# Rescheduling the carry-tail steps, the tail stores and the expert-row gathers across the engines of the two edge passes

A Trainium2 kernel in raw Bass, reviewed for correctness before it was run.

## The reference

~~~python
import numpy as np
import jax
import jax.numpy as jnp
def _softmax(x, axis=-1):
    return jax.nn.softmax(x, axis=axis)
def _gelu(x):
    return jax.nn.gelu(x, approximate=True)
def _silu(x):
    return jax.nn.silu(x)
def _sigmoid(x):
    return jax.nn.sigmoid(x)
def _layernorm(x, axis=-1, eps=1e-05):
    m = jnp.mean(x, axis=axis, keepdims=True)
    v = jnp.var(x, axis=axis, keepdims=True)
    return (x - m) / jnp.sqrt(v + eps)
def _scatter_add(tgt, idx, src, axis=0):
    return tgt.at[idx].add(src)
def _segment_sum(src, seg, n):
    return jax.ops.segment_sum(src, seg, n)
kernel_name = 'mk_gps_d1_gnn_r8_370fe0'
def setup_inputs(seed: int=0):
    np.random.seed(seed)
    _w = jnp.asarray
    def _rec_inputs():
        import jax
        import jax.numpy as jnp
        _gk = jax.random.key(seed)
        x = -0.0006008 + 1.001 * jax.random.normal(jax.random.fold_in(_gk, 1), (6250, 256), jnp.float32)
        _s = jax.random.randint(jax.random.fold_in(_gk, 2), (50000,), 0, 6250, jnp.int32)
        _d = jax.random.randint(jax.random.fold_in(_gk, 3), (50000,), 0, 6250, jnp.int32)
        _loop = jnp.arange(6250, dtype=jnp.int32)
        src = jnp.concatenate([_s, _d, _loop])
        dst = jnp.concatenate([_d, _s, _loop])
        _o = jnp.argsort(dst, stable=True)
        src = src[_o]
        dst = dst[_o]
        return (x, src, dst)
    x, src, dst = _rec_inputs()
    def _L0_gnn_setup():
        import jax, jax.numpy as jnp
        import numpy as np
        N_NODES = 1250
        N_RAND_EDGES = 40000
        IN_DIM = 256
        HIDDEN = 64
        HEADS = 8
        OUT_DIM = 256
        NEG_SLOPE = 0.2
        def gat_conv(x, W, attn_l, attn_r, src, dst, n_nodes):
            H, D = attn_l.shape
            feat = (x @ W).reshape(n_nodes, H, D)
            el = jnp.einsum('nhd,hd->nh', feat, attn_l)
            er = jnp.einsum('nhd,hd->nh', feat, attn_r)
            e = jax.nn.leaky_relu(el[src] + er[dst], NEG_SLOPE)
            m = jax.ops.segment_max(e, dst, num_segments=n_nodes)
            ex = jnp.exp(e - m[dst])
            denom = jax.ops.segment_sum(ex, dst, num_segments=n_nodes)
            alpha = ex / denom[dst]
            out = jax.ops.segment_sum(alpha[:, :, None] * feat[src], dst, num_segments=n_nodes)
            return out.reshape(n_nodes, H * D)
        key = jax.random.key(seed)
        ks = jax.random.split(key, 9)
        h = jax.random.normal(ks[0], (N_NODES, IN_DIM), dtype=jnp.float32)
        src = jnp.concatenate([jax.random.randint(ks[1], (N_RAND_EDGES,), 0, N_NODES, dtype=jnp.int32), jnp.arange(N_NODES, dtype=jnp.int32)])
        dst = jnp.concatenate([jax.random.randint(ks[2], (N_RAND_EDGES,), 0, N_NODES, dtype=jnp.int32), jnp.arange(N_NODES, dtype=jnp.int32)])
        def glorot(k, shape):
            fan = shape[0] + shape[-1]
            s = jnp.sqrt(2.0 / fan).astype(jnp.float32)
            return jax.random.normal(k, shape, dtype=jnp.float32) * s
        W1 = glorot(ks[3], (IN_DIM, HEADS * HIDDEN))
        attn_l1 = glorot(ks[4], (HEADS, HIDDEN))
        attn_r1 = glorot(ks[5], (HEADS, HIDDEN))
        W2 = glorot(ks[6], (HEADS * HIDDEN, OUT_DIM))
        attn_l2 = glorot(ks[7], (1, OUT_DIM))
        attn_r2 = glorot(ks[8], (1, OUT_DIM))
        return {'h': h, 'W1': W1, 'attn_l1': attn_l1, 'attn_r1': attn_r1, 'W2': W2, 'attn_l2': attn_l2, 'attn_r2': attn_r2, 'src': src, 'dst': dst}
    _L0_gnn_all = _L0_gnn_setup()
    _L0_gnn_in = {k: v for k, v in _L0_gnn_all.items() if k in ('W1', 'attn_l1', 'attn_r1', 'W2', 'attn_l2', 'attn_r2')}
    del _L0_gnn_all
    def _L0_mix_setup():
        import jax, jax.numpy as jnp
        import numpy as np
        NUM_HEADS = 8
        key = jax.random.key(seed)
        ks = jax.random.split(key, 5)
        B, N, C = (8, 2048, 256)
        x = jax.random.normal(ks[0], (B, N, C), dtype=jnp.float32)
        Wq = jax.random.normal(ks[1], (C, C), dtype=jnp.float32) * 0.02
        Wkv = jax.random.normal(ks[2], (2 * C, C), dtype=jnp.float32) * 0.02
        Wproj = jax.random.normal(ks[3], (C, C), dtype=jnp.float32) * 0.02
        bproj = jnp.zeros((C,), dtype=jnp.float32)
        return {'x': x, 'Wq': Wq, 'Wkv': Wkv, 'Wproj': Wproj, 'bproj': bproj}
    _L0_mix_all = _L0_mix_setup()
    _L0_mix_in = {k: v for k, v in _L0_mix_all.items() if k in ('Wq', 'Wkv', 'Wproj', 'bproj')}
    del _L0_mix_all
    def _L0_ffn_setup():
        import jax, jax.numpy as jnp
        import numpy as np
        BN_EPS = 0.001
        def _bn(h, g, b, m, v):
            return g * (h - m) * jax.lax.rsqrt(v + BN_EPS) + b
        key = jax.random.key(seed)
        ks = jax.random.split(key, 8)
        B, F, Df = (256, 64, 256)
        E, H, D = (8, 256, 256)
        s1 = 1.0 / np.sqrt(Df)
        s2 = 1.0 / np.sqrt(H)
        return {'x': jax.random.normal(ks[0], (B, F, Df), jnp.float32), 'Wr': jax.random.normal(ks[1], (Df, E), jnp.float32) * s1, 'br': jnp.zeros((E,), jnp.float32), 'W1': jax.random.normal(ks[2], (E, Df, H), jnp.float32) * s1, 'b1': jnp.zeros((E, H), jnp.float32), 'g1': jnp.ones((E, H), jnp.float32), 'be1': jnp.zeros((E, H), jnp.float32), 'm1': jnp.zeros((E, H), jnp.float32), 'v1': jnp.ones((E, H), jnp.float32), 'W2': jax.random.normal(ks[3], (E, H, H), jnp.float32) * s2, 'b2': jnp.zeros((E, H), jnp.float32), 'g2': jnp.ones((E, H), jnp.float32), 'be2': jnp.zeros((E, H), jnp.float32), 'm2': jnp.zeros((E, H), jnp.float32), 'v2': jnp.ones((E, H), jnp.float32), 'Wo': jax.random.normal(ks[4], (E, H, D), jnp.float32) * s2, 'bo': jnp.zeros((E, D), jnp.float32)}
    _L0_ffn_all = _L0_ffn_setup()
    _L0_ffn_in = {k: v for k, v in _L0_ffn_all.items() if k in ('Wr', 'br', 'W1', 'b1', 'g1', 'be1', 'm1', 'v1', 'W2', 'b2', 'g2', 'be2', 'm2', 'v2', 'Wo', 'bo')}
    del _L0_ffn_all
    return {'x': x, 'src': src, 'dst': dst, 'L0_gnn_W1': _L0_gnn_in['W1'], 'L0_gnn_attn_l1': _L0_gnn_in['attn_l1'], 'L0_gnn_attn_r1': _L0_gnn_in['attn_r1'], 'L0_gnn_W2': _L0_gnn_in['W2'], 'L0_gnn_attn_l2': _L0_gnn_in['attn_l2'], 'L0_gnn_attn_r2': _L0_gnn_in['attn_r2'], 'L0_mix_Wq': _L0_mix_in['Wq'], 'L0_mix_Wkv': _L0_mix_in['Wkv'], 'L0_mix_Wproj': _L0_mix_in['Wproj'], 'L0_mix_bproj': _L0_mix_in['bproj'], 'L0_ffn_Wr': _L0_ffn_in['Wr'], 'L0_ffn_br': _L0_ffn_in['br'], 'L0_ffn_W1': _L0_ffn_in['W1'], 'L0_ffn_b1': _L0_ffn_in['b1'], 'L0_ffn_g1': _L0_ffn_in['g1'], 'L0_ffn_be1': _L0_ffn_in['be1'], 'L0_ffn_m1': _L0_ffn_in['m1'], 'L0_ffn_v1': _L0_ffn_in['v1'], 'L0_ffn_W2': _L0_ffn_in['W2'], 'L0_ffn_b2': _L0_ffn_in['b2'], 'L0_ffn_g2': _L0_ffn_in['g2'], 'L0_ffn_be2': _L0_ffn_in['be2'], 'L0_ffn_m2': _L0_ffn_in['m2'], 'L0_ffn_v2': _L0_ffn_in['v2'], 'L0_ffn_Wo': _L0_ffn_in['Wo'], 'L0_ffn_bo': _L0_ffn_in['bo']}
def reference(x, src, dst, L0_gnn_W1, L0_gnn_attn_l1, L0_gnn_attn_r1, L0_gnn_W2, L0_gnn_attn_l2, L0_gnn_attn_r2, L0_mix_Wq, L0_mix_Wkv, L0_mix_Wproj, L0_mix_bproj, L0_ffn_Wr, L0_ffn_br, L0_ffn_W1, L0_ffn_b1, L0_ffn_g1, L0_ffn_be1, L0_ffn_m1, L0_ffn_v1, L0_ffn_W2, L0_ffn_b2, L0_ffn_g2, L0_ffn_be2, L0_ffn_m2, L0_ffn_v2, L0_ffn_Wo, L0_ffn_bo):
    import jax
    import jax.numpy as jnp
    def _L0_gnn_ref(h, W1, attn_l1, attn_r1, W2, attn_l2, attn_r2, src, dst):
        import jax, jax.numpy as jnp
        import numpy as np
        N_NODES = 1250
        N_RAND_EDGES = 40000
        IN_DIM = 256
        HIDDEN = 64
        HEADS = 8
        OUT_DIM = 256
        NEG_SLOPE = 0.2
        def gat_conv(x, W, attn_l, attn_r, src, dst, n_nodes):
            H, D = attn_l.shape
            feat = (x @ W).reshape(n_nodes, H, D)
            el = jnp.einsum('nhd,hd->nh', feat, attn_l)
            er = jnp.einsum('nhd,hd->nh', feat, attn_r)
            e = jax.nn.leaky_relu(el[src] + er[dst], NEG_SLOPE)
            m = jax.ops.segment_max(e, dst, num_segments=n_nodes)
            ex = jnp.exp(e - m[dst])
            denom = jax.ops.segment_sum(ex, dst, num_segments=n_nodes)
            alpha = ex / denom[dst]
            out = jax.ops.segment_sum(alpha[:, :, None] * feat[src], dst, num_segments=n_nodes)
            return out.reshape(n_nodes, H * D)
        n = h.shape[0]
        x = gat_conv(h, W1, attn_l1, attn_r1, src, dst, n)
        x = jax.nn.elu(x)
        out = gat_conv(x, W2, attn_l2, attn_r2, src, dst, n)
        return out
    def _L0_mix_ref(x, Wq, Wkv, Wproj, bproj):
        import jax, jax.numpy as jnp
        import numpy as np
        NUM_HEADS = 8
        B, N, C = x.shape
        h = NUM_HEADS
        d = C // h
        q = jnp.einsum('bnc,oc->bno', x, Wq).reshape(B, N, h, d).transpose(0, 2, 1, 3)
        kv = jnp.einsum('bnc,oc->bno', x, Wkv).reshape(B, N, 2, h, d)
        k = kv[:, :, 0].transpose(0, 2, 1, 3)
        v = kv[:, :, 1].transpose(0, 2, 1, 3)
        q = jax.nn.elu(q) + 1.0
        k = jax.nn.elu(k) + 1.0
        k_sum = k.sum(axis=2)
        D_inv = 1.0 / jnp.maximum(jnp.einsum('bhnd,bhd->bhn', q, k_sum), 1e-06)
        context = jnp.einsum('bhnd,bhne->bhde', k, v)
        attn = jnp.einsum('bhnd,bhde->bhne', q, context) * D_inv[..., None]
        out = attn.transpose(0, 2, 1, 3).reshape(B, N, C)
        out = jnp.einsum('bnc,oc->bno', out, Wproj) + bproj
        return out
    def _L0_ffn_ref(x, Wr, br, W1, b1, g1, be1, m1, v1, W2, b2, g2, be2, m2, v2, Wo, bo):
        import jax, jax.numpy as jnp
        import numpy as np
        BN_EPS = 0.001
        def _bn(h, g, b, m, v):
            return g * (h - m) * jax.lax.rsqrt(v + BN_EPS) + b
        feat = jnp.mean(x, axis=0)
        w = jax.nn.softmax(feat @ Wr + br, axis=-1)
        h = jnp.einsum('bfd,edh->bfeh', x, W1) + b1
        h = jax.nn.relu(_bn(h, g1, be1, m1, v1))
        h = jnp.einsum('bfeh,ehk->bfek', h, W2) + b2
        h = jax.nn.relu(_bn(h, g2, be2, m2, v2))
        y = jnp.einsum('bfeh,ehd->bfed', h, Wo) + bo
        return jnp.einsum('bfed,fe->bfd', y, w)
    xn = _layernorm(x, axis=-1)
    x = x + _L0_gnn_ref(xn, L0_gnn_W1, L0_gnn_attn_l1, L0_gnn_attn_r1, L0_gnn_W2, L0_gnn_attn_l2, L0_gnn_attn_r2, src, dst) + _L0_mix_ref(xn[None], L0_mix_Wq, L0_mix_Wkv, L0_mix_Wproj, L0_mix_bproj)[0]
    x = x + _L0_ffn_ref(_layernorm(x, axis=-1)[None], L0_ffn_Wr, L0_ffn_br, L0_ffn_W1, L0_ffn_b1, L0_ffn_g1, L0_ffn_be1, L0_ffn_m1, L0_ffn_v1, L0_ffn_W2, L0_ffn_b2, L0_ffn_g2, L0_ffn_be2, L0_ffn_m2, L0_ffn_v2, L0_ffn_Wo, L0_ffn_bo)[0]
    return x
_drawn_inputs = setup_inputs
def setup_inputs(seed=0):
    import zlib
    import numpy as np
    out = dict(_drawn_inputs(seed))
    spreads = {'L0_mix_bproj': (0.0, 0.1),
     'L0_ffn_br': (0.0, 0.1),
     'L0_ffn_b1': (0.0, 0.321),
     'L0_ffn_g1': (1.0, 0.2),
     'L0_ffn_be1': (0.0, 0.332),
     'L0_ffn_m1': (0.0, 0.325),
     'L0_ffn_v1': (1.0, 0.6),
     'L0_ffn_b2': (0.0, 0.1),
     'L0_ffn_g2': (1.0, 0.2),
     'L0_ffn_be2': (0.0, 0.1),
     'L0_ffn_m2': (0.0, 0.1),
     'L0_ffn_v2': (1.0, 0.559),
     'L0_ffn_bo': (0.0, 0.1)}
    factors = {'L0_gnn_attn_r1': 3.377,
     'L0_gnn_attn_l2': 3.061,
     'L0_gnn_attn_r2': 8.0,
     'L0_mix_Wq': 8.0,
     'L0_mix_Wkv': 8.0,
     'L0_mix_Wproj': 8.0}
    for name, (base, spread) in spreads.items():
        noise = np.random.default_rng([zlib.crc32(name.encode()), seed]).standard_normal(out[name].shape)
        drawn = base * np.exp(spread * noise) if base else spread * noise
        out[name] = jnp.asarray(drawn.astype(out[name].dtype))
    for name, factor in factors.items():
        out[name] = (out[name] * factor).astype(out[name].dtype)
    return out
~~~

## The kernel before

This version passed the check below.

Parts that the change does not touch are left out, as marked.

~~~python
import concourse.bass as bass
from concourse import mybir
from contextlib import ExitStack
F32 = mybir.dt.float32
BF16 = mybir.dt.bfloat16
F32R = mybir.dt.float32r
I32 = mybir.dt.int32
ALU = mybir.AluOpType
ACT = mybir.ActivationFunctionType
AX = mybir.AxisListType
P = 128
NODES = 6250
D = 256
BK = 112
NB = 56
NP = NB * BK
EDGES = 106250
G = 15
T = NB * G
Q = 14
PB = NB // Q
J = T // Q
CAP = P * J
KB = NB // Q
GN = KB * BK
TR = P + 1
NROW = 1 + Q * TR
E = 8
HEADS = 8
MH = D // HEADS
BIG = 1.0e30
ROUND = 12582912.0
NONE = 4.0e6
CW = 2 * (P + 1)
HALVES = [(0, 8), (8, 15)]
LENGTH = [c1 - c0 for c0, c1 in HALVES]
GB = 7
XB = NB // GB
# ... lines 39 to 65 left out
class Steps:
# ... lines 67 to 77 left out
    def end(self):
        assert self.n == self.per, (self.n, self.per)
def broad(ap, n):
    return ap.unsqueeze(len(ap.shape)).to_broadcast([*ap.shape, n])
class Scope:
# ... lines 83 to 93 left out
    def sb(self, name, shape, dt=F32):
        return self.stack.enter_context(self.nc.sbuf_tensor(f"{self.tag}_{name}", shape, dt))
    def ps(self, name, shape, dt=F32):
        return self.stack.enter_context(self.nc.psum_tensor(f"{self.tag}_{name}", shape, dt))
    def sem(self, name):
        self.held.append(self.nc.alloc_semaphore(f"{self.tag}_{name}"))
# ... lines 100 to 104 left out
def node_pass(nc, a, k):
    with Scope(nc, "na") as s:
# ... lines 107 to 148 left out
        def _(sp):
# ... lines 150 to 158 left out
            for pad, flat in ((k.dst_pad, a["dst"].rearrange("p t -> (p t)")), (k.src_pad, a["src"].rearrange("p t -> (p t)"))):
                sp.dma_start(pad[CAP:CAP + Q * CAP], flat).then_inc(pad_out, 16)
                sp.dma_start(pad[0:CAP], flat[0:CAP]).then_inc(pad_out, 16)
                sp.dma_start(pad[CAP + Q * CAP:2 * CAP + Q * CAP], flat[0:CAP]).then_inc(pad_out, 16)
            sp.wait_ge(blanked, 1)
            starts = a["starts"].rearrange("(p c t) h -> p c (t h)", p=P, c=GB)
# ... lines 165 to 167 left out
            def keep_turned(n, b, use):
                wait_apart(sp, nc.sync, xt_ready, n + 1, passed_sp)
                sp.dma_start(k.turned[:, bass.ds(n * 2 * BK, 2 * BK)], xt[:, b, :, :].rearrange("p m v -> p (m v)")
                             ).then_inc(xt_out[b], 16)
# ... lines 172 to 176 left out
        @block.gpsimd
        def _(pool):
            nc.gpsimd.iota(io_i[:, :], [[1, P]], base=0, channel_multiplier=0).then_inc(iota_made, 1)
            nc.gpsimd.iota(iop_i[:, :], [[0, 1]], base=0, channel_multiplier=1).then_inc(iota_made, 1)
            nc.gpsimd.memset(blank[:, :], 0.0).then_inc(blanked, 1)
        @block.vector
        def _(dve):
# ... lines 184 to 226 left out
            def norm(n, b):
                wait(dve, t_ready, n - 1)
                nc.vector.tensor_scalar(xn[:, b, :], x[:, bass.ds(n, 1), :].rearrange("p a d -> p (a d)"),
                                        mv[:, bass.ds(n, 1), 0:1].rearrange("p a d -> p (a d)"),
                                        rstd[:, bass.ds(n, 1)], ALU.subtract, ALU.mult).then_inc(xn_ready, 1)
            norm(0, 0)
            def vec(n, b, use):
# ... lines 234 to 250 left out
        def _(act):
            act.wait_ge(mv_ready, 1)
            nc.scalar.activation(sd[:, :], rstd[:, :], ACT.Sqrt).then_inc(rstd_ready, 1)
            def turned(n, b, use):
                act.wait_ge(t_ready, n + 1)
                wait(act, f_ready, n - 1)
                wait(act, xt_out[b], use * 16)
                nc.scalar.copy(xt[:, b, :, :], p_t[b][:, 0:2 * BK].rearrange("p (m v) -> p m v", m=2)).then_inc(xt_ready, 1)
            turned(0, 0, 0)
            def sca(n, b, use):
# ... lines 261 to 266 left out
                act.wait_ge(lr_copied, n + 1)
                act.dma_start(a["table1"][bass.ds(n * BK, BK), :], frow[:, b, :]).then_inc(row_out[b], 16)
            sweep(act, sca)
            act.dma_start(a["er1"].rearrange("(n p) h -> p n h", p=BK), k.er[:, :, :]).then_inc(er_out, 16)
# ... lines 271 to 274 left out
        def _(pe):
            def transposes(n, b):
                pe.wait_ge(xn_ready, n + 1)
                wait(pe, xt_ready, n - 1)
                for m in range(2):
                    last = nc.tensor.transpose(p_t[b][:, m * BK:(m + 1) * BK], xn[:, b, m * P:(m + 1) * P], k.ident[0:BK, 0:BK])
                last.then_inc(t_ready, 1)
            def products(n, b):
                pe.wait_ge(xt_ready, n + 1)
# ... lines 284 to 307 left out
            nc.tensor.matmul(p_h, zero[:, 0:NB], zero[:, 0:BK], start=False, stop=True,
                             skip_group_check=True).then_inc(acc_ready, 1)
def scatter_starts(nc, k, pool, starts, width, ready, done):
    for n in range(NB):
        wait(pool, ready, n + 1 if ready else 0)
        nc.gpsimd.indirect_dma_start(
            out=starts, out_offset=bass.IndirectOffsetOnAxis(ap=k.index[:, 0, n:n + 1], axis=0),
            in_=k.er[:, n, 0:width], in_offset=None, bounds_check=P * T - 1, oob_is_err=False).then_inc(done, 16)
def index_pass(nc, a, k):
    with Scope(nc, "at") as s:
# ... lines 318 to 384 left out
        QB = [(i * 4, min(i * 4 + 4, Q)) for i in range(4)]
        def take(eng, i, pad, done):
            for q in range(Q):
                first = eng.value_load(par[0:1, i, q:q + 1], min_val=0, max_val=(Q + 1) * CAP)
                for j, edges in enumerate(pad):
                    eng.dma_start(took[:, 2 * j + i, q, :],
                                  edges[bass.ds(first, CAP)].rearrange("(p j) -> p j", p=P)).then_inc(done, 16)
        @block.sync
        def _(sp):
# ... lines 394 to 396 left out
        @block.gpsimd
        def _(pool):
            nc.gpsimd.iota(at_i[:, :], [[1, J]], base=0, channel_multiplier=J).then_inc(iota_made, 1)
            pool.wait_ge(index_ready, 1)
            scatter_starts(nc, k, pool, a["starts"], 8, None, scattered)
            pool.wait_ge(piece_ready, 1)
            nc.gpsimd.indirect_dma_start(out=k.ali_dst[:, :], out_offset=None, in_=k.dst_pad.unsqueeze(1),
                                         in_offset=bass.IndirectOffsetOnAxis(ap=ali_i[:, 0:1], axis=0)).then_inc(piece_in, 16)
            pool.wait_ge(piece_in, 16)
            pool.wait_ge(scattered, 16 * NB)
        @block.scalar
        def _(act):
# ... lines 409 to 412 left out
        def _(dve):
            c = Steps(dve, step)
            V = nc.vector
# ... lines 416 to 669 left out
class Mixing:
    HALF = NB // 2
    def __init__(self, nc, a, k, s, tails, stored):
        self.nc, self.a, self.k, self.tails = nc, a, k, tails
        self.wkv = s.sb("wkv", [P, 2, 512])
# ... lines 675 to 718 left out
    def load_query(self, sp, t):
# ... lines 720 to 722 left out
        sp.dma_start(self.x[:, t % 2, :], self.a["x"][t * BK:(t + 1) * BK, :]).then_inc(self.x_in[t % 2], 16)
    def sync(self, sp, n, half):
        t = self.tiles(n)[half]
        if n < self.HALF:
# ... lines 727 to 875 left out
    def turn_back(self, pe, t):
# ... lines 877 to 880 left out
        last.then_inc(self.turned, 1)
    def output(self, pe, t):
        nc = self.nc
        pe.wait_ge(self.att_kept, t + 1)
# ... lines 885 to 889 left out
    def tensor(self, pe):
        tails = self.tails
        for n in range(NB):
            t0, t1 = self.tiles(n)
            q = n // PB - 1 if n % PB == 0 and n else None
            q1 = n // PB - 1 if n % PB == 1 and n > PB else None
            if n < self.HALF:
                self.project(pe, t0)
                if q is not None:
                    tails.tensor_turn(pe, q)
                    tails.tensor_back(pe, q)
                if q1 is not None:
                    tails.tensor_spread(pe, q1)
                self.context(pe, t0)
                self.project(pe, t1)
                if q is not None:
                    tails.tensor_sum(pe, q)
                self.context(pe, t1)
            else:
                self.weigh(pe, t0)
                if q is not None:
                    tails.tensor_turn(pe, q)
                self.turn_back(pe, t0)
                if q1 is not None:
                    tails.tensor_spread(pe, q1)
                self.output(pe, t0)
                if q is not None:
                    tails.tensor_back(pe, q)
                self.weigh(pe, t1)
                self.turn_back(pe, t1)
                self.output(pe, t1)
                if q is not None:
                    tails.tensor_sum(pe, q)
        tails.tensor_turn(pe, Q - 1)
        tails.tensor_back(pe, Q - 1)
        tails.tensor_sum(pe, Q - 1)
    def sync_start(self, sp, n):
        pass
    def pool(self, pool, n):
        pass
    def pool_last(self, pool):
        pass
    def vector_last(self, dve):
        self.tails.vector_scan(dve, Q - 1)
        self.tails.vector_shift(dve, Q - 1)
        self.tails.vector_scale(dve, Q - 1)
        self.tails.vector_join(dve, Q - 1)
    def scalar_first(self, act):
        pass
    def scalar_last(self, act):
        self.tails.scalar_exp(act, Q - 1)
class Tails:
    def __init__(self, nc, a, k, L, s, sums):
        self.nc, self.k, self.L, self.tails = nc, k, L, sums
        H, R, W = L.heads, L.row, L.width
        self.fin = s.sb("fin", [P, R])
        self.chain = s.sb("chain", [H, 2, P])
# ... lines 947 to 974 left out
    def tensor_turn(self, pe, q):
        L = self.L
# ... lines 977 to 987 left out
    def tensor_back(self, pe, q):
        H = self.L.heads
# ... lines 990 to 1009 left out
    def vector_scale(self, dve, q):
        nc, L = self.nc, self.L
        W, H = L.width, L.heads
# ... lines 1013 to 1016 left out
    def tensor_sum(self, pe, q):
        nc, L = self.nc, self.L
        W, H = L.width, L.heads
# ... lines 1020 to 1023 left out
    def vector_join(self, dve, q):
        nc, L = self.nc, self.L
        W, H = L.width, L.heads
        c = Steps(dve, self.step)
        c.base, c.n = q * 6, 1
        wait(dve, self.out, 16 * (2 * q + 2) if q else 0)
        c(nc.vector.tensor_tensor(self.tl[:, 0:W].rearrange("p (h e) -> p h e", h=H),
                                  self.cb[:, 0:W].rearrange("p (h e) -> p h e", h=H), broad(self.ss[:, 1, :], L.dim), ALU.mult))
# ... lines 1032 to 1040 left out
    def tensor_spread(self, pe, q):
        nc, L = self.nc, self.L
        pe.wait_ge(self.ready, q + 1)
        R = L.row
        if R > 512:
            nc.tensor.matmul(self.p_w[:, 0:512], self.sel[:, :], self.cr[:, 0:512], start=True, stop=True)
            last = nc.tensor.matmul(self.p_x[:, self.at_c:self.at_c + R - 512], self.sel[:, :], self.cr[:, 512:R],
                                    start=True, stop=True)
        else:
            last = nc.tensor.matmul(self.p_w[:, 0:R], self.sel[:, :], self.cr[:, :], start=True, stop=True)
        last.then_inc(self.spread, 1)
    def scalar_carry(self, act, q):
        nc, W = self.nc, self.L.width
        act.wait_ge(self.spread, q + 1)
        act.wait_ge(self.ready, q + 1)
        if self.L.row > 512:
            nc.scalar.copy(self.cb[:, 0:512], self.p_w[:, 0:512])
            last = nc.scalar.copy(self.cb[:, 512:self.L.row], self.p_x[:, self.at_c:self.at_c + self.L.row - 512])
        else:
            last = nc.scalar.copy(self.cb[:, :], self.p_w[:, 0:self.L.row])
        last.then_inc(self.cb_ready, 1)
    def vector(self, dve, n, j):
        q = n // PB - 1
        if q < 0:
            return
        at = n % PB * G + j
        if at == 5:
            self.vector_scan(dve, q)
        if at == 10:
            self.vector_shift(dve, q)
        if at == 13:
            self.vector_scale(dve, q)
        if at == G + 3:
            self.vector_join(dve, q)
    def scalar(self, act, n, j):
        q = n // PB - 1
        if q < 0:
            return
        at = n % PB * G + j
        if at == 11:
            self.scalar_exp(act, q)
        if at == G + 11 and q < Q - 1:
            self.scalar_carry(act, q)
    def sync_none(self, sp):
        sp.wait_ge(self.none_set, 1)
        sp.dma_start(self.tails[0:1, :], self.none[:, :]).then_inc(self.out, 16)
        sp.dma_start(self.tails[TR:TR + 1, :], self.none[:, :]).then_inc(self.out, 16)
    def sync_out(self, sp, q):
        sp.wait_ge(self.ready, q + 1)
        sp.wait_ge(self.out, 16 * (2 * q + 2))
        sp.dma_start(self.tails[1 + q * TR:1 + q * TR + P, :], self.tl[:, :]).then_inc(self.out, 16)
        if q < Q - 1:
            sp.dma_start(self.tails[(q + 2) * TR:(q + 2) * TR + 1, :], self.cr[P - 1:P, :]).then_inc(self.out, 16)
    def outs(self, q):
        return 16 * (2 + 2 * (q + 1) - (1 if q == Q - 1 else 0))
def edge_pass(nc, a, k, L, work_of):
    H, W, R, dim, AH = L.heads, L.width, L.row, L.dim, L.act_heads
    table, er_table, starts, EW, sums, tails_out = ((a["table1"], a["er1"], a["starts"], 8, a["sums1"], k.tails1) if L is L1 else
                                                    (a["table2"], a["er2"], k.starts2, 1, a["sums2"], k.tails2))
    G1 = G + 1
    with Scope(nc, "e" + L.name[1]) as s:
        er = s.sb("er", [P, T, EW])
        er0 = s.sb("er0", [P, Q, 8])
        er_ali = s.sb("er_ali", [Q, 8])
        ali_in, ali_out = s.sem("ali_in"), s.sem("ali_out")
        B = L.buffers
        rows = s.sb("rows", [P, B, G, L.table])
        ring = s.sb("ring", [P, 2, 8, R])
        z = s.sb("z", [P, H, G])
        eext = s.sb("eext", [P, H, G1])
        rflat = s.sb("rflat", [P, H * G1 + 1])
        rext = rflat[:, 0:H * G1].rearrange("p (h j) -> p h j", h=H)
        kext = s.sb("kext", [P, H, G1])
        fext = s.sb("fext", [P, H, G1])
        mext = s.sb("mext", [P, 2, H, G1])
        d = s.sb("d", [P, H, G1])
        wr = s.sb("wr", [P, 2, H, G1])
        dext = s.sb("dext", [P, 2, H, G1])
        er_in, er0_in, step, er_ready = s.sem("er_in"), s.sem("er0_in"), s.sem("step"), s.sem("er_ready")
        head_step = s.sem("head_step")
        rows_in = s.sems("rows_in", B)
        d_ready, wr_ready = s.sem("d_ready"), s.sem("wr_ready")
        scaled, summed = s.sem("scaled"), s.sem("summed")
        dm_ready, den_ready = s.sems("dm_ready"), s.sem("den_ready")
        stored = s.sems("stored")
        tails = Tails(nc, a, k, L, s, tails_out)
        work = work_of(nc, a, k, s, tails, stored)
        block = s.block()
        final = ring[:, 1, LENGTH[1] - 1, :]
        @block.sync
        def _(sp):
            sp.wait_ge(ali_out, 16)
            sp.dma_start(er[:, :, :].rearrange("p (q j) h -> p q (j h)", q=Q), starts.rearrange("(q p j) h -> p q (j h)", p=P, q=Q)).then_inc(er_in, 16)
            out = sums.rearrange("(q p j) r -> q p j r", p=P, q=Q)
            work.sync_first(sp)
            tails.sync_none(sp)
            for n in range(NB):
                work.sync_start(sp, n)
                for i, (c0, c1) in enumerate(HALVES):
                    if i == 0 and n % PB == 1 and n > PB:
                        tails.sync_out(sp, n // PB - 1)
                    work.sync(sp, n, i)
                    sp.wait_ge(summed, n * G + c1)
                    sp.wait_ge(dm_ready[i], n + 1)
                    sp.dma_start(out[n // PB, :, n % PB * G + c0:n % PB * G + c1, :], ring[:, i, 0:c1 - c0, :]).then_inc(stored[i], 16)
            work.sync_last(sp)
            sp.wait_ge(tails.out, tails.outs(Q - 1))
            sp.wait_ge(stored[0], 16 * NB)
            sp.wait_ge(stored[1], 16 * NB)
        @block.gpsimd
        def _(pool):
            nc.gpsimd.indirect_dma_start(out=er_ali[:, :], out_offset=None, in_=er_table,
                                         in_offset=bass.IndirectOffsetOnAxis(ap=k.ali_dst[:, 0:1], axis=0)).then_inc(ali_in, 16)
            pool.wait_ge(ali_in, 16)
            nc.gpsimd.indirect_dma_start(
                out=starts, out_offset=bass.IndirectOffsetOnAxis(ap=k.ali_row[:, 0:1], axis=0),
                in_=er_ali[:, 0:EW], in_offset=None, bounds_check=P * T - 1, oob_is_err=False).then_inc(ali_out, 16)
            for q in range(Q):
                nc.gpsimd.indirect_dma_start(out=er0[:, q, :], out_offset=None, in_=er_table,
                                             in_offset=bass.IndirectOffsetOnAxis(ap=k.dst0[:, q:q + 1], axis=0)
                                             ).then_inc(er0_in, 16)
            for n in range(NB):
                for g in range(G):
                    wait(pool, summed, (n - B) * G + g + 1)
                    nc.gpsimd.indirect_dma_start(out=rows[:, n % B, g, :], out_offset=None, in_=table,
                                                 in_offset=bass.IndirectOffsetOnAxis(ap=k.src[:, n * G + g:n * G + g + 1], axis=0)
                                                 ).then_inc(rows_in[n % B], 16)
                work.pool(pool, n)
            work.pool_last(pool)
        @block.vector
        def _(dve):
            c = Steps(dve, step)
            work.vector_first(dve)
            tails.vector_first(dve, c)
            c(nc.vector.memset(ring[:, :, :, :], 0.0))
            c(nc.vector.memset(mext[:, 1, :, G:G1], -BIG))
            c(nc.vector.memset(dext[:, 1, :, G:G1], 0.0))
            c(nc.vector.memset(rflat[:, :], -BIG))
            c(nc.vector.memset(kext[:, :, 0:1], 0.0))
            c(nc.vector.memset(kext[:, :, 1:2], 1.0))
            dve.wait_ge(er_in, 16)
            dve.wait_ge(er0_in, 16 * Q)
            c.done()
            c(nc.vector.tensor_copy(er[:, :, 0:H].rearrange("p (q j) h -> p q j h", q=Q)[:, :, 0, :], er0[:, :, 0:H]))
            c.done()
            for h in range(H):
# ... lines 1187 to 1193 left out
            def head(n):
                b = n % 2
                dve.wait_ge(rows_in[n % B], (n // B + 1) * 16 * G)
                ch(nc.vector.tensor_tensor(z[:, :, :], rows[:, n % B, :, W:W + H].rearrange("p j h -> p h j"),
                                           er[:, n * G:(n + 1) * G, 0:H].rearrange("p j h -> p h j"), ALU.add))
                ch(nc.vector.tensor_copy(eext[:, :, 0:1], mext[:, 1 - b, :, G:G1]))
# ... lines 1200 to 1216 left out
            for n in range(NB):
                b, rb = n % 2, n % B
                dve.wait_ge(wr_ready, n + 1)
                if AH < H:
                    v = rows[:, rb, :, AH * dim:W].rearrange("p j (h e) -> p j h e", h=H - AH)
                    c(nc.vector.tensor_tensor(v, v, broad(wr[:, b, AH:H, 1:G1].rearrange("p h j -> p j h"), dim), ALU.mult))
                wait(dve, stored[0], n * 16)
                wait(dve, summed, n * G)
                wait(dve, den_ready, n)
# ... lines 1226 to 1232 left out
                dve.wait_ge(scaled, n * G + 1)
                nc.vector.tensor_tensor(ring[:, 0, 0, 0:W], ring[:, 0, 0, 0:W], rows[:, rb, 0, 0:W], ALU.add).then_inc(summed, 1)
                c.done()
                nc.vector.tensor_tensor_scan(dext[:, b, :, :].rearrange(flat), kext[:, :, :].rearrange(flat),
                                             wr[:, b, :, :].rearrange(flat), 0.0, ALU.mult, ALU.add).then_inc(den_ready, 1)
                for i, (c0, c1) in enumerate(HALVES):
                    if i == 1:
                        wait(dve, stored[1], n * 16)
                    for j in range(max(c0, 1), c1):
                        if j == L.ahead and n < NB - 1:
# ... lines 1243 to 1245 left out
                        if j == G - 1 and n:
                            wait(dve, tails.kept, n // PB)
                        prev = ring[:, i, j - c0 - 1, 0:W] if j > c0 else ring[:, 1 - i, LENGTH[1 - i] - 1, 0:W]
                        dve.wait_ge(scaled, n * G + (j + 1))
                        dve.wait_ge(summed, n * G + j)
                        nc.vector.scalar_tensor_tensor(ring[:, i, j - c0, 0:W], prev, kext[:, 0, j + 1:j + 2],
                                                       rows[:, rb, j, 0:W], ALU.mult, ALU.add).then_inc(summed, 1)
            work.vector_last(dve)
        @block.scalar
        def _(act):
            work.scalar_first(act)
            act.wait_ge(er_ready, 1)
            for n in range(NB):
# ... lines 1259 to 1265 left out
                for i, (c0, c1) in enumerate(HALVES):
# ... lines 1267 to 1274 left out
                    act.wait_ge(den_ready, n + 1)
                    wait(act, stored[i], n * 16)
                    nc.scalar.copy(ring[:, i, 0:c1 - c0, W:W + H], dext[:, b, :, 1 + c0:1 + c1].rearrange("p h j -> p j h"))
                    nc.scalar.copy(ring[:, i, 0:c1 - c0, L.max:R],
# ... lines 1279 to 1287 left out
def hidden_pass(nc, a, k):
    L = L1
    with Scope(nc, "hi") as s:
# ... lines 1291 to 1320 left out
        @block.gpsimd
        def _(pool):
            def scatter(n):
                pool.wait_ge(er_kept, n + 1)
                nc.gpsimd.indirect_dma_start(
                    out=k.starts2, out_offset=bass.IndirectOffsetOnAxis(ap=k.index[:, 0, n:n + 1], axis=0),
                    in_=k.er[:, n, 0:1], in_offset=None, bounds_check=P * T - 1, oob_is_err=False).then_inc(scattered, 16)
            for n in range(NB):
                b = n % (2 * KB)
                wait(pool, agg_ready, n - 2 * KB + 1)
                for i, (at, src) in enumerate([(1, a["sums1"]), (2, k.tails1)]):
                    nc.gpsimd.indirect_dma_start(out=rows[:, b, i, :], out_offset=None, in_=src,
                                                 in_offset=bass.IndirectOffsetOnAxis(ap=k.index[:, at, n:n + 1], axis=0)
                                                 ).then_inc(rows_in[b], 16)
                if n >= 2 * KB:
                    scatter(n - 2 * KB)
            for n in range(NB - 2 * KB, NB):
                scatter(n)
            pool.wait_ge(scattered, 16 * NB)
        @block.vector
        def _(dve):
# ... lines 1342 to 1351 left out
            def shares(g):
# ... lines 1353 to 1355 left out
                for i in range(KB):
                    dve.wait_ge(rows_in[gb * KB + i], g // 2 * 32 + 32)
                c1(nc.vector.tensor_tensor(m[:, :, :], at[:, :, 0, L.max:L.row], at[:, :, 1, L.max:L.row], ALU.max))
                c1.done()
# ... lines 1360 to 1375 left out
            def elu(n, b):
                dve.wait_ge(ex_ready, n + 1)
                wait(dve, t_ready, n - 1)
                nc.vector.scalar_tensor_tensor(hid[:, b, :], ex[:, b, :], -1.0, pos[:, b, :], ALU.add,
                                               ALU.add).then_inc(hid_ready, 1)
# ... lines 1381 to 1399 left out
        def _(act):
# ... lines 1401 to 1404 left out
            def turned(n, b):
                act.wait_ge(t_ready, n + 1)
                wait(act, f_ready, n - 1)
                nc.scalar.copy(ht[:, b, :, :].rearrange("p k v -> p (k v)"), p_t[b][:, 0:4 * BK]).then_inc(ht_ready, 1)
            def out(n, b):
                act.wait_ge(f_ready, n + 1)
                wait(act, row_out[b], n // 2 * 16)
                nc.scalar.copy(frow[:, b, :], p_f[b][0:BK, 0:L2.table]).then_inc(row_copied, 1)
                nc.scalar.copy(k.er[:, n, :], p_f[b][0:BK, D + 8:D + 16]).then_inc(er_kept, 1)
                act.wait_ge(row_copied, n + 1)
# ... lines 1415 to 1438 left out
        def _(pe):
# ... lines 1440 to 1447 left out
            for n in range(NB):
# ... lines 1449 to 1451 left out
                for kt in range(4):
                    last = nc.tensor.transpose(p_t[b][:, kt * BK:(kt + 1) * BK], hid[:, b, kt * P:(kt + 1) * P],
                                               k.ident[0:BK, 0:BK])
                last.then_inc(t_ready, 1)
                if n:
                    product(n - 1, 1 - b)
            product(NB - 1, 1)
class Experts:
    LAST = (Q + 2) * PB
    def __init__(self, nc, a, k, s, tails, stored):
        self.nc, self.a, self.k, self.tails, self.stored = nc, a, k, tails, stored
        R = L2.row
# ... lines 1464 to 1515 left out
    def at(self, f, e, mt):
        return (f * E + e) * 2 + mt
    def valid(self, f):
        return 0 <= f < Q
    def sync_first(self, sp):
        a = self.a
        for i in range(4):
            sp.dma_start(self.wf1[:, 2 * i:2 * i + 2, :, :],
                         a["f1"][2 * i:2 * i + 2, :, :].rearrange("e (k p) n -> p e k n", p=P)).then_inc(self.f1_in[i], 16)
            if i == 0:
                for j, name in enumerate(("b1", "g1", "be1", "m1", "v1", "b2", "g2", "be2", "m2", "v2")):
                    sp.dma_start(self.bn[:, j, :], a[name].rearrange("p e k -> p (e k)")).then_inc(self.bn_in, 16)
                sp.dma_start(self.wr[:, :, :], a["wr"].rearrange("(k p) n -> p k n", p=P)).then_inc(self.wr_in, 16)
# ... lines 1529 to 1537 left out
    def load_rest(self, sp, g):
        wait(sp, self.y_out, 16 * (g - 2))
        row = sp.value_load(self.k.block[0:1, 1, g:g + 1], min_val=0, max_val=NP - GN)
        sp.dma_start(self.y[:, g % 3, :, :], self.a["res"][bass.ds(row, GN), :].rearrange("(n p) d -> p n d", p=BK)
                     ).then_inc(self.res_in[g % 3], 16)
    def store(self, sp, f):
        sp.wait_ge(self.y_added, 2 * E * (f + 1))
        sp.wait_ge(self.bias_added, 2 * (f + 1))
        row = sp.value_load(self.k.block[0:1, 1, f:f + 1], min_val=0, max_val=NP - GN)
        sp.wait_ge(self.y_out, 16 * f) if f else None
        sp.dma_start(self.a["out"][bass.ds(row, GN), :].rearrange("(n p) d -> p n d", p=BK),
                     self.y[:, f % 3, :, :]).then_inc(self.y_out, 16)
    def sync(self, sp, n, half):
        r, kq = n // PB, n % PB
        if kq == 1 and half == 0 and self.valid(r - 3):
            self.store(sp, r - 3)
        if kq == 1 and half == 1 and self.valid(r - 1):
            self.load_rest(sp, r - 1)
    def sync_last(self, sp):
        for n in range(NB, self.LAST + 3):
            if n == NB + 1:
                self.tails.sync_out(sp, Q - 1)
            self.sync(sp, n, 0)
            self.sync(sp, n, 1)
        sp.wait_ge(self.y_out, 16 * Q)
    def gather(self, pool, g):
        nc = self.nc
        pool.wait_ge(self.stored[0], 16 * PB * (g + 1))
        pool.wait_ge(self.stored[1], 16 * PB * (g + 1))
        pool.wait_ge(self.tails.out, self.tails.outs(g))
        wait(pool, self.t_ready, 2 * g)
        if g == 0:
            pool.wait_ge(self.ordered, 1)
        for i in range(KB):
            for j, src in enumerate((self.a["sums2"][0:(g + 1) * CAP, :], self.k.tails2[0:1 + (g + 1) * TR, :])):
                nc.gpsimd.indirect_dma_start(out=self.rows[:, i, j, :], out_offset=None, in_=src,
                                             in_offset=bass.IndirectOffsetOnAxis(
                                                 ap=self.index[:, 1 + j, g * KB + i:g * KB + i + 1], axis=0)
                                             ).then_inc(self.rows_in[i], 16)
    def pool(self, pool, n):
        if n % PB == 2 and n >= PB:
            self.gather(pool, n // PB - 1)
    def pool_last(self, pool):
        self.gather(pool, Q - 1)
    def vector_first(self, dve):
        nc, k, bn, scale, shift = self.nc, self.k, self.bn, self.scale, self.shift
        c = Steps(dve, self.first_step)
        nc.vector.memset(self.bo[:, :, :], 0.0).then_inc(self.bo_set, 1)
        for q in range(Q):
            first = dve.value_load(k.block[0:1, 0, q:q + 1], min_val=0, max_val=NB - KB)
            c(nc.vector.tensor_copy(self.index[:, :, q * KB:(q + 1) * KB], k.index[:, :, bass.ds(first, KB)]))
            c(nc.vector.tensor_copy(self.has[:, q * KB:(q + 1) * KB], k.has[:, bass.ds(first, KB)]))
        dve.wait_ge(self.bn_in, 160)
        for i in range(2):
            last = nc.vector.tensor_scalar(shift[:, i, :], bn[:, 5 * i + 4, :], 1e-3, None, ALU.add)
        last.then_inc(self.bn_asked, 1)
        dve.wait_ge(self.bn_done, 1)
        c(nc.vector.reciprocal(scale[:, :, :], scale[:, :, :]))
        c.done()
        nc.vector.sem_inc(self.ordered)
        for i in range(2):
            c(nc.vector.tensor_tensor(scale[:, i, :], scale[:, i, :], bn[:, 5 * i + 1, :], ALU.mult))
# ... lines 1600 to 1632 left out
    def below(self, dve, g):
        nc, L = self.nc, L2
        for i in range(KB):
            dve.wait_ge(self.rows_in[i], 32 * (g + 1))
        c = self.join_steps(dve, g, 0)
        c(nc.vector.tensor_tensor(self.m[:, :], self.rows[:, :, 0, L.max], self.rows[:, :, 1, L.max], ALU.max))
# ... lines 1639 to 1655 left out
    def join(self, dve, g, i):
# ... lines 1657 to 1664 left out
        c.done()
        nc.vector.tensor_tensor(y, rows[:, i, 1, 0:D], y, ALU.add).then_inc(self.joined, 1)
        dve.wait_ge(self.joined, KB * g + i + 1)
        c(nc.vector.bn_stats(self.stats[:, i, :], y))
# ... lines 1669 to 1685 left out
    def gates(self, dve, g):
# ... lines 1687 to 1696 left out
        nc.vector.tensor_tensor(self.lg[:, :, :], self.lg[:, :, :], broad(self.top[:, :], E), ALU.subtract
                                ).then_inc(self.lg_ready, 1)
    def gate_shares(self, dve, g):
        nc = self.nc
# ... lines 1701 to 1760 left out
    def turned(self, act, g, bank):
        act.wait_ge(self.t_ready, 2 * g + bank + 1)
        wait(act, self.gate_ready, g)
        wait(act, self.a_filled, self.at(g, 0, 0))
# ... lines 1765 to 1769 left out
    def scalar(self, act, n, j):
        nc, r, kq = self.nc, n // PB, n % PB
        f, g = r - 2, r - 1
        if self.valid(f):
# ... lines 1774 to 1777 left out
            if kq == 0 and j == 7:
                act.wait_ge(self.lg_ready, f + 1)
                wait(act, self.w_ready, f)
                nc.scalar.activation(self.lge[:, :, :], self.lg[:, :, :], ACT.Exp).then_inc(self.lge_ready, 1)
# ... lines 1782 to 1839 left out
    def turn(self, pe, g):
# ... lines 1841 to 1843 left out
        for i in range(KB):
# ... lines 1845 to 1851 left out
            if i % 2:
                last.then_inc(self.t_ready, 1)
    def gate(self, pe, g):
        nc = self.nc
# ... lines 1856 to 1870 left out
        nc, k = self.nc, self.k
        pe.wait_ge(self.w_ready, f + 1)
        pe.wait_ge(self.tails.cb_ready, min(f + 2, Q - 1))
        pe.wait_ge(self.tails.ready, min(f + 2, Q))
        nc.tensor.transpose(self.p_u[0][0:KB * E, 0:BK],
                            self.w[:, :, :].rearrange("p i e -> p (i e)"), k.ident[0:BK, 0:BK]).then_inc(self.w_turned, 1)
    def tensor(self, pe):
        tails = self.tails
        for r in range(Q + 3):
            f, g, o, q = r - 2, r - 1, r - 3, r - 1
            on = self.valid(f)
            for e in range(E):
                if e == 7 and self.valid(g):
                    self.turn(pe, g)
                if on and e < E - 1:
                    self.first_layer(pe, f, e + 1)
                if e == 0 and self.valid(q):
                    tails.tensor_turn(pe, q)
                if e == 3 and 0 <= q < Q - 1:
                    tails.tensor_spread(pe, q)
                if e == 4 and on:
                    self.turn_weights(pe, f)
                if e == 5 and on:
                    self.bias(pe, f)
                if on:
                    self.second_layer(pe, f, e)
                if e == 0 and self.valid(q):
                    tails.tensor_back(pe, q)
                if e == 7 and self.valid(g):
                    pe.wait_ge(self.xt_ready, 2 * (g + 1))
                    if g == 0:
                        for i in range(4):
                            pe.wait_ge(self.f1_in[i], 16)
                    self.first_layer(pe, g, 0)
                if e == 0 and self.valid(o):
                    self.outputs(pe, o, E - 1)
                if e > 0 and on:
                    self.outputs(pe, f, e - 1)
                if e == 1 and self.valid(q):
                    if on:
                        pe.wait_ge(self.lg_ready, f + 1)
                    tails.tensor_sum(pe, q)
                if e == 7 and self.valid(g):
                    self.gate(pe, g)
def gps_kernel(nc, a):
    def scratch(name, shape, dt=F32):
        return nc.dram_tensor("scratch_" + name, shape, dt, kind="Internal").ap()
    with Scope(nc, "k") as k:
        k.turned = scratch("turned", (P, NB * 2 * BK))
        k.queries = scratch("queries", (P, NB * 2 * BK))
        k.dst_pad = scratch("dst_pad", ((Q + 2) * CAP,), I32)
        k.src_pad = scratch("src_pad", ((Q + 2) * CAP,), I32)
        k.starts2 = scratch("starts_b", (P * T, 1))
        k.tails1 = scratch("tails_a", (NROW, L1.row))
        k.tails2 = scratch("tails_b", (NROW, L2.row))
        k.iota = k.sb("iota", [P, P])
        k.iop = k.sb("iop", [P, 1])
        k.ident = k.sb("ident", [P, P])
        k.index = k.sb("index", [BK, 3, NB], I32)
        k.has = k.sb("has", [BK, NB])
        k.block = k.sb("block", [P, 2, Q], I32)
        k.src = k.sb("src", [P, T], I32)
        k.same = k.sb("same", [P, T])
        k.ali_dst = k.sb("ali_dst", [Q, 1], I32)
# ... lines 1935 to 1947 left out
_SHAPES = {
# ... lines 1949 to 1952 left out
def kernel(**inputs):
# ... lines 1954 to 1977 left out
    for name, array in given.items():
        array = np.ascontiguousarray(array)
        arrays[f"in_{name}"] = array
        a[name] = nc.dram_tensor(f"in_{name}", array.shape, mybir.dt.from_np(array.dtype), kind="ExternalInput").ap()
    for name, shape in _SHAPES.items():
        a[name] = nc.dram_tensor(f"scratch_{name}", shape, F32, kind="Internal").ap()
    a["out"] = nc.dram_tensor("out", (NP, D), F32, kind="ExternalOutput").ap()
# ... lines 1985 to 1988 left out
~~~

## The change

The tail of each block (scan, shift, scale, join) should finish inside the first trip after the block, so that the sync engine can store it sooner. The tensor-engine lists are reordered so the tail transposes and sums queue behind fewer unrelated products. In the second layer the expert gathers are issued two trips later, one at a time between the edge-row gathers, so the Pool queue neither stalls on the tail store nor bursts. A small Pool memset spaces out the layer-2 gathers.

~~~diff
--- before.py
+++ after.py
@@ -911,22 +911,22 @@
                     tails.tensor_turn(pe, q)
                 self.turn_back(pe, t0)
                 if q1 is not None:
                     tails.tensor_spread(pe, q1)
-                self.output(pe, t0)
                 if q is not None:
                     tails.tensor_back(pe, q)
+                self.output(pe, t0)
                 self.weigh(pe, t1)
+                if q is not None:
+                    tails.tensor_sum(pe, q)
                 self.turn_back(pe, t1)
                 self.output(pe, t1)
-                if q is not None:
-                    tails.tensor_sum(pe, q)
         tails.tensor_turn(pe, Q - 1)
         tails.tensor_back(pe, Q - 1)
         tails.tensor_sum(pe, Q - 1)
     def sync_start(self, sp, n):
         pass
-    def pool(self, pool, n):
+    def pool(self, pool, n, j):
         pass
     def pool_last(self, pool):
         pass
     def vector_last(self, dve):
@@ -1063,24 +1063,24 @@
         q = n // PB - 1
         if q < 0:
             return
         at = n % PB * G + j
-        if at == 5:
+        if at == 3:
             self.vector_scan(dve, q)
-        if at == 10:
+        if at == 6:
             self.vector_shift(dve, q)
-        if at == 13:
+        if at == 8:
             self.vector_scale(dve, q)
-        if at == G + 3:
+        if at == 12:
             self.vector_join(dve, q)
     def scalar(self, act, n, j):
         q = n // PB - 1
         if q < 0:
             return
         at = n % PB * G + j
-        if at == 11:
+        if at == 6:
             self.scalar_exp(act, q)
-        if at == G + 11 and q < Q - 1:
+        if at == G + 6 and q < Q - 1:
             self.scalar_carry(act, q)
     def sync_none(self, sp):
         sp.wait_ge(self.none_set, 1)
         sp.dma_start(self.tails[0:1, :], self.none[:, :]).then_inc(self.out, 16)
@@ -1100,8 +1100,9 @@
     G1 = G + 1
     with Scope(nc, "e" + L.name[1]) as s:
         er = s.sb("er", [P, T, EW])
         er0 = s.sb("er0", [P, Q, 8])
+        pace = s.sb("pace", [P, 16])
         er_ali = s.sb("er_ali", [Q, 8])
         ali_in, ali_out = s.sem("ali_in"), s.sem("ali_out")
         B = L.buffers
         rows = s.sb("rows", [P, B, G, L.table])
@@ -1136,9 +1137,9 @@
             tails.sync_none(sp)
             for n in range(NB):
                 work.sync_start(sp, n)
                 for i, (c0, c1) in enumerate(HALVES):
-                    if i == 0 and n % PB == 1 and n > PB:
+                    if i == 1 and n % PB == 0 and n:
                         tails.sync_out(sp, n // PB - 1)
                     work.sync(sp, n, i)
                     sp.wait_ge(summed, n * G + c1)
                     sp.wait_ge(dm_ready[i], n + 1)
@@ -1164,9 +1165,11 @@
                     wait(pool, summed, (n - B) * G + g + 1)
                     nc.gpsimd.indirect_dma_start(out=rows[:, n % B, g, :], out_offset=None, in_=table,
                                                  in_offset=bass.IndirectOffsetOnAxis(ap=k.src[:, n * G + g:n * G + g + 1], axis=0)
                                                  ).then_inc(rows_in[n % B], 16)
-                work.pool(pool, n)
+                    if L is L2:
+                        nc.gpsimd.memset(pace[:, :], 0.0)
+                    work.pool(pool, n, g)
             work.pool_last(pool)
         @block.vector
         def _(dve):
             c = Steps(dve, step)
@@ -1554,32 +1557,35 @@
         if kq == 1 and half == 1 and self.valid(r - 1):
             self.load_rest(sp, r - 1)
     def sync_last(self, sp):
         for n in range(NB, self.LAST + 3):
-            if n == NB + 1:
+            self.sync(sp, n, 0)
+            if n == NB:
                 self.tails.sync_out(sp, Q - 1)
-            self.sync(sp, n, 0)
             self.sync(sp, n, 1)
         sp.wait_ge(self.y_out, 16 * Q)
-    def gather(self, pool, g):
+    def gather(self, pool, g, i, j):
         nc = self.nc
-        pool.wait_ge(self.stored[0], 16 * PB * (g + 1))
-        pool.wait_ge(self.stored[1], 16 * PB * (g + 1))
-        pool.wait_ge(self.tails.out, self.tails.outs(g))
-        wait(pool, self.t_ready, 2 * g)
-        if g == 0:
-            pool.wait_ge(self.ordered, 1)
-        for i in range(KB):
-            for j, src in enumerate((self.a["sums2"][0:(g + 1) * CAP, :], self.k.tails2[0:1 + (g + 1) * TR, :])):
-                nc.gpsimd.indirect_dma_start(out=self.rows[:, i, j, :], out_offset=None, in_=src,
-                                             in_offset=bass.IndirectOffsetOnAxis(
-                                                 ap=self.index[:, 1 + j, g * KB + i:g * KB + i + 1], axis=0)
-                                             ).then_inc(self.rows_in[i], 16)
-    def pool(self, pool, n):
-        if n % PB == 2 and n >= PB:
-            self.gather(pool, n // PB - 1)
+        if i == 0 and j == 0:
+            pool.wait_ge(self.stored[0], 16 * PB * (g + 1))
+            pool.wait_ge(self.stored[1], 16 * PB * (g + 1))
+            pool.wait_ge(self.tails.out, self.tails.outs(g))
+            wait(pool, self.t_ready, 2 * g)
+            if g == 0:
+                pool.wait_ge(self.ordered, 1)
+        src = self.k.tails2[0:1 + (g + 1) * TR, :] if j else self.a["sums2"][0:(g + 1) * CAP, :]
+        nc.gpsimd.indirect_dma_start(out=self.rows[:, i, j, :], out_offset=None, in_=src,
+                                     in_offset=bass.IndirectOffsetOnAxis(
+                                         ap=self.index[:, 1 + j, g * KB + i:g * KB + i + 1], axis=0)
+                                     ).then_inc(self.rows_in[i], 16)
+    def pool(self, pool, n, j):
+        if n % PB == 0 and n >= 2 * PB and j < 2 * KB:
+            self.gather(pool, n // PB - 2, j // 2, j % 2)
     def pool_last(self, pool):
-        self.gather(pool, Q - 1)
+        for g in (Q - 2, Q - 1):
+            for i in range(KB):
+                for j in range(2):
+                    self.gather(pool, g, i, j)
     def vector_first(self, dve):
         nc, k, bn, scale, shift = self.nc, self.k, self.bn, self.scale, self.shift
         c = Steps(dve, self.first_step)
         nc.vector.memset(self.bo[:, :, :], 0.0).then_inc(self.bo_set, 1)
@@ -1885,9 +1891,13 @@
                 if on and e < E - 1:
                     self.first_layer(pe, f, e + 1)
                 if e == 0 and self.valid(q):
                     tails.tensor_turn(pe, q)
-                if e == 3 and 0 <= q < Q - 1:
+                if e == 1 and self.valid(q):
+                    if on:
+                        pe.wait_ge(self.lg_ready, f + 1)
+                    tails.tensor_sum(pe, q)
+                if e == 2 and 0 <= q < Q - 1:
                     tails.tensor_spread(pe, q)
                 if e == 4 and on:
                     self.turn_weights(pe, f)
                 if e == 5 and on:
@@ -1905,12 +1915,8 @@
                 if e == 0 and self.valid(o):
                     self.outputs(pe, o, E - 1)
                 if e > 0 and on:
                     self.outputs(pe, f, e - 1)
-                if e == 1 and self.valid(q):
-                    if on:
-                        pe.wait_ge(self.lg_ready, f + 1)
-                    tails.tensor_sum(pe, q)
                 if e == 7 and self.valid(g):
                     self.gate(pe, g)
 def gps_kernel(nc, a):
     def scratch(name, shape, dt=F32):
~~~

## The check

The check is the build for the chip, then a run in the instruction-level simulator with its race detector on. The run must end, and the outputs must be finite and agree with the reference within bounds. The ways it can end:

A. it passes
B. a data race: two accesses to the same memory (SBUF, PSUM or DRAM) that nothing orders, a PSUM bank conflict among them
C. a semaphore race: a wait that different increments can meet, or an increment or clear that is not ordered with a wait and can change what the wait sees
D. deadlock or hang: instructions wait on each other for ever, whether the build finds the cycle, the simulator stops, or the run times out
E. NaN or inf turns up in an output or on the way
F. wrong values: finite, but they differ from the reference by more than the check allows
G. a read of memory that was never written or still holds another tile's data, or an access out of bounds
H. the build refuses the kernel: no space, an operand or instruction that the hardware rules do not allow, or a check of the builder such as low-precision accumulation
I. the chip stops the program with an error

## The review, before the run

The arithmetic barely changes. The risk is in the order of waits between engines.

**Gather coverage.** The old code issued g = 0..12 in the loop and 13 at the end. The new test `n % PB == 0 and n >= 2 * PB` covers n = 8..52, so g = 0..11, and `pool_last` adds 12 and 13. The guard `j < 2 * KB` gives eight pieces, (i, j) = (0,0)..(3,1). Each `rows_in[i]` therefore still rises by 32 per g, matching `32 * (g + 1)` in `below`.

The guarding waits run only for the first piece, but the others follow on the same queue. Reuse of `rows` is still held by `wait(pool, self.t_ready, 2 * g)`. Safe.

**Pool against Vector.** Piece p of gather g is issued after a row gather that needs `summed` at (4(g+2) − B)·15 + p + 1.
- With B = 3, Vector is in trip 4(g+1)+1, one trip after the new join, so `below` at kq ≥ 2 is satisfied.
- A larger B only makes Pool wait for `tails.out`.
- B = 2 would put the last piece at kq = 2, j = 7. B is not shown, but the chosen offset fits 3.

**Tail store.** `sync_out` now waits for `ready` between the two halves of trip n = 4(q+1). Join runs at j = 12 of that trip. Vector's second half needs `stored[1]` from trip n−1, already issued. The `out` counts are unchanged: 32 from `sync_none`, then 32 per q, but 16 for the last q. `join` still waits 16(2q+2) before rewriting `tl`. In `Experts`, `sync(n, 1)` does nothing at kq = 0, and `sync_last` keeps the order. Safe for layer 2.

**Least trusted place: `tails.sync_out` before `work.sync(sp, n, 1)` in the Mixing pass.** `ready` needs join, and join needs `tensor_sum`. On PE that follows `project(pe, t1)` in the first half of the pass and `weigh(pe, t1)` in the second. If `sync(n, 1)` itself loads t1, the cycle closes: load behind `sync_out`, sum behind t1's product. If loads run one tile ahead, t1 was fetched by `sync(n, 0)` and nothing closes. The body is not shown. Double-buffered `x[:, t % 2, :]` and a separate `load_query` helper suggest prefetch, but do not prove it.

**Vector and Scalar slots.** All of 3, 6, 8, 12 lie in the Vector range 1..14. Shift and exp now share j = 6. Vector enters j = 6 needing `scaled` only to n·15 + 6, which Scalar has produced before its own j = 6 work, so this does not lock. Scale at 8 needs `tensor_back`, now ahead of `output(t0)` but behind `turn_back(t0)`. Carry at G+6 needs `tensor_spread`, also behind `turn_back(t0)`. Both need t0's attention ready by about j = 6 to 8, and the reordering suggests that was considered.

**Experts on PE.** `tensor_sum` keeps its `lg_ready` wait. Scalar waits on that same value at j = 7, so gates run by then, before join at 12. Ahead of the sum remain `first_layer(f, 2)` and `outputs(o, 7)`, whose inputs should be ready early in kq = 0. Spread at e = 2 waits for `ready`, so it cannot overwrite a sum still being read.

**PSUM.** The chain turn, scan, back, scale, sum, join, spread, carry stays serial through its semaphores. Moving `tensor_back` and `tensor_sum` around Mixing products adds a conflict only if they share a bank. The first half already interleaved them without an added wait.

**`pace`.** The memsets rewrite the same 64 bytes on one in-order engine, and nothing reads them. The Trainium skill's GPSIMD page warns about reads of partitions that another core wrote; here each core rewrites only its own. A strict detector could still object to an unsignalled rewrite. The space cost is negligible unless SBUF is already full.

**Numerics and indices.** The sliced sources, offsets and operand shapes are identical.

The visible counts balance. The open suspicion is a cycle through Mixing's loads.

A 0.56, B 0.09, C 0.02, D 0.27, E 0.01, F 0.02, G 0.01, H 0.01, I 0.01

Forecast: A

## The result

The version failed with a data race.

~~~text
RaceCondition: Single-core race (core 0)
WRITE(e2_pace) without proper synchronization with prior op WRITE(e2_pace) which is Pool instruction #1108, but this WRITE is only synchronized with Pool instructions through #1090.
Prior Instruction I-21662 :  PL Memset out=[dt.float32@e2_pace_set:[[16, 128], [1, 16]]] mode=Const constant=0 
Current Instruction I-21666 :  PL Memset out=[dt.float32@e2_pace_set:[[16, 128], [1, 16]]] mode=Const constant=0 
~~~

## The repair

A later version passed the same check. Against the failing version:

~~~diff
--- before.py
+++ after.py
@@ -1095,19 +1095,19 @@
         return 16 * (2 + 2 * (q + 1) - (1 if q == Q - 1 else 0))
 def edge_pass(nc, a, k, L, work_of):
     H, W, R, dim, AH = L.heads, L.width, L.row, L.dim, L.act_heads
     table, er_table, starts, EW, sums, tails_out = ((a["table1"], a["er1"], a["starts"], 8, a["sums1"], k.tails1) if L is L1 else
                                                     (a["table2"], a["er2"], k.starts2, 1, a["sums2"], k.tails2))
     G1 = G + 1
     with Scope(nc, "e" + L.name[1]) as s:
         er = s.sb("er", [P, T, EW])
         er0 = s.sb("er0", [P, Q, 8])
-        pace = s.sb("pace", [P, 16])
+        pace, paced = s.sb("pace", [P, 16]), s.sem("paced")
         er_ali = s.sb("er_ali", [Q, 8])
         ali_in, ali_out = s.sem("ali_in"), s.sem("ali_out")
         B = L.buffers
         rows = s.sb("rows", [P, B, G, L.table])
         ring = s.sb("ring", [P, 2, 8, R])
         z = s.sb("z", [P, H, G])
         eext = s.sb("eext", [P, H, G1])
         rflat = s.sb("rflat", [P, H * G1 + 1])
         rext = rflat[:, 0:H * G1].rearrange("p (h j) -> p h j", h=H)
@@ -1161,19 +1161,20 @@
                                              in_offset=bass.IndirectOffsetOnAxis(ap=k.dst0[:, q:q + 1], axis=0)
                                              ).then_inc(er0_in, 16)
             for n in range(NB):
                 for g in range(G):
                     wait(pool, summed, (n - B) * G + g + 1)
                     nc.gpsimd.indirect_dma_start(out=rows[:, n % B, g, :], out_offset=None, in_=table,
                                                  in_offset=bass.IndirectOffsetOnAxis(ap=k.src[:, n * G + g:n * G + g + 1], axis=0)
                                                  ).then_inc(rows_in[n % B], 16)
                     if L is L2:
-                        nc.gpsimd.memset(pace[:, :], 0.0)
+                        wait(pool, paced, n * G + g)
+                        nc.gpsimd.memset(pace[:, :], 0.0).then_inc(paced, 1)
                     work.pool(pool, n, g)
             work.pool_last(pool)
         @block.vector
         def _(dve):
             c = Steps(dve, step)
             work.vector_first(dve)
             tails.vector_first(dve, c)
             c(nc.vector.memset(ring[:, :, :, :], 0.0))
             c(nc.vector.memset(mext[:, 1, :, G:G1], -BIG))
~~~

## Which parts matter

Each of these was run through the same check:

- only the part of the repair at lines 1104 to 1104 (from `pace = s.sb("pace", [P, 16])`) of the failing version: failed with a data race, as before

## Why

**The fault.** The new line in the Pool loop of `edge_pass` is

`nc.gpsimd.memset(pace[:, :], 0.0)`

It runs once per (n, g) under `if L is L2`. That is NB · G = 56 · 15 = 840 writes of one `[P, 16]` float32 buffer. No `.then_inc` follows the memset, and no wait before the next memset concerns the previous one.

**How the message arises.** In adjacent trips the Pool queue holds a row gather, a memset, the next row gather and the next memset. The waits in that stretch are `wait(pool, summed, (n - B) * G + g + 1)` and, in some trips, the waits at the head of `gather`.

`summed` is raised by Vector for work on rows that Pool gathered earlier. A wait on it can show at most that older Pool work is done. It cannot show that the memset just issued has finished, because that memset signals nobody. The row gather's `rows_in` increment belongs to the gather, and Pool never waits on it in this loop.

The tool says the same. Both accesses are Pool memsets of `e2_pace_set`, over 128 partitions and 16 elements. The later one "is only synchronized with Pool instructions through #1090", while the earlier one is #1108. The detector does not count program order on Pool as ordering between these two writes. It wants a completion signal that the second write has waited for.

The numbers would fit the first two memsets. If #1090 is the last Pool instruction before this pass and waits are not numbered, the two `ali` indirect DMAs, 14 `er0` gathers and one row gather are #1091 to #1107, and the first memset is #1108. The printout does not state that baseline, so the trip remains a likely reading.

**The repair.** Three edits belong together.
- `paced = s.sem("paced")` allocates the semaphore.
- `.then_inc(paced, 1)` signals each memset's completion.
- `wait(pool, paced, n * G + g)` stands before the memset.

Before trip (n, g) exactly n·15 + g memsets have been issued, so the wait asks for all of them. The first asks for 0. `scatter_starts`, called with `None` for `ready`, already passes 0 to `wait`, so that value must be harmless. The last wait asks for 55·15 + 14 = 839, and 839 increments precede it.

The run of the declaration alone failed as before, so the two edits in the loop are what matter; they need the declaration only for the name. The increment without the wait, and the wait without the increment, were not run separately. By the code, the first adds no order, and the second would wait for an increment that never comes.

The repair gives a real order between the memsets. It corrects no value, though: every write stores 0.0 in the same bytes and no printed line reads `pace`. In effect it satisfies the detector. It also makes Pool wait for each memset before issuing the next, which may change the spacing that the memset provides. No timing is shown.

**What has nothing to do with it.** The moved tail steps, the earlier `sync_out`, the split `gather` and the reordered tensor-engine lists are unchanged in the version that passed.

**What is not settled.** Dropping the memset altogether would remove this race too, by the code (not run). Left-out lines might in principle use `pace`, but it is new in this change and the diff adds no other use.

## On a chip

Probably only the checker objects. Every memset stores the same 0.0 in the same bytes, no printed line reads `pace`, and the Trainium skill's GPSIMD reference says each Q7 core serves its own 16 partitions and warns of a later Pool instruction reading what a different core wrote, which does not occur here. This rests on the code and that page; nothing was run on a chip.

## The review in hindsight

The review came to the right line and then let it go: "The memsets rewrite the same 64 bytes on one in-order engine, and nothing reads them." That shows the values cannot go wrong. It does not show that the two writes are ordered in the sense of a check that runs with a race detector. The next sentence but one, "A strict detector could still object to an unsignalled rewrite", named the true cause, yet B received 0.09.

The unchecked assumption was that issue order on one engine counts as synchronisation. The kernel argues against it. Vector waits on its own increments, as in `dve.wait_ge(summed, n * G + j)` before a `scalar_tensor_tensor` that itself raises `summed`, and `c.done()` stands between dependent Vector steps. The other printed Pool writes carry a `.then_inc`. The memset was the one printed Pool write without one, and it sat in a loop over a single buffer.

The least trust went to `tails.sync_out` standing before `work.sync(sp, n, 1)`, with 0.27 for a deadlock. The version that passed keeps that order, so no cycle is there. The review said openly that the body was not printed.

Its counts for the gathers, the `out` values and the Pool-against-Vector order are consistent with the later pass.

## What to carry to other kernels

When a change adds a Pool instruction only for its timing, treat its output buffer like any other: find the completion signal and the wait, or the explicit drain, that order each write against the previous one. Here the detector did not accept program order on one engine, even for identical writes that nothing reads. The version that passed put an increment on each memset and a wait for the exact count before the next one; allocating the semaphore alone left the race in place.
